# A change to a kernel

A Trainium2 kernel in Tile for eight cores. Each change is traced through the code before it is run; then its result is given, and at the end why.

## The inputs

From the reference program:

~~~python
kernel_name = 'mk_adaln_d1_jaxref_r8_06623f'
~~~

The reference program's inputs, by name, type and shape, before any split over the cores:

~~~text
L0_attn_x: bfloat16 [1, 1024, 256]
L0_attn_norm_w: bfloat16 [256]
L0_attn_wq: bfloat16 [2048, 256]
L0_attn_wk: bfloat16 [2048, 256]
L0_attn_wv: bfloat16 [2048, 256]
L0_attn_wo: bfloat16 [256, 2048]
L0_attn_qA: bfloat16 [16, 256]
L0_attn_qB: bfloat16 [2048, 16]
L0_attn_kA: bfloat16 [16, 256]
L0_attn_kB: bfloat16 [2048, 16]
L0_attn_vA: bfloat16 [16, 256]
L0_attn_vB: bfloat16 [2048, 16]
L0_attn_oA: bfloat16 [16, 2048]
L0_attn_oB: bfloat16 [256, 16]
L0_ffn_gate_w: bfloat16 [8, 256]
L0_ffn_w1: bfloat16 [8, 256, 176]
L0_ffn_w3: bfloat16 [8, 256, 176]
L0_ffn_w2: bfloat16 [8, 176, 256]
L0_ffn_sw1: bfloat16 [256, 352]
L0_ffn_sw3: bfloat16 [256, 352]
L0_ffn_sw2: bfloat16 [352, 256]
L0_c: bfloat16 [1, 256]
L0_wmod: bfloat16 [256, 1536]
~~~

## The kernel

This version passes the check below.

~~~python
import math
import ml_dtypes
import numpy as np
from concourse import bass, mybir
dt = mybir.dt
BF = dt.bfloat16
HF = dt.float16
F32 = dt.float32
ALU = mybir.AluOpType
AF = mybir.ActivationFunctionType
AX = mybir.AxisListType
ALL = ("core_a", "core_b", "hbm")
L = 1024
NT = 8
D = 256
NE, I, SI = 8, 176, 352
EI = NE * I
FI = EI + SI
NCH = 14
NWARM = 15
def input_shard_spec():
    return {
        "L0_attn_x": (None, ALL, None),
        "L0_attn_wq": (ALL, None),
        "L0_attn_wk": (ALL, None),
        "L0_attn_wv": (ALL, None),
        "L0_attn_wo": (None, ALL),
        "L0_attn_qB": (ALL, None),
        "L0_attn_kB": (ALL, None),
        "L0_attn_vB": (ALL, None),
        "L0_attn_oA": (None, ALL),
    }
def _tables():
    theta = (1.0 / 10000.0 ** (np.arange(64, dtype=np.float32) / 64)).astype(np.float32)
    ang = (np.arange(L, dtype=np.float32)[None, :] * theta[:, None]).astype(np.float32)
    rope = np.stack([np.cos(ang), np.sin(ang), -np.sin(ang)], 1)
    rope = np.concatenate([rope, rope], 0)
    p = (np.arange(128) % 64)[:, None]
    c = np.arange(128)[None, :]
    mask = np.where((c <= p + 64) & (c >= p + 1), 0.0, -1e30)
    mask0 = np.where(c >= 64, mask, -1e30)
    b = ml_dtypes.bfloat16
    small = np.concatenate([np.eye(128), mask, mask0], 1).astype(b)
    small = np.concatenate([small.view(np.uint16), np.eye(128).astype(np.float16).view(np.uint16)], 1).view(b)
    sel = np.repeat(np.eye(NE), I, axis=1)
    return rope.astype(np.float16), small, sel.astype(b)
def kernel(tc, ins, outs):
    nc = tc.nc
    out = outs[0]
    g = {k.replace("L0_", "").replace("attn_", "").replace("ffn_", ""): v for k, v in ins.items()}
    rope_np, small_np, sel_np = _tables()
    rope_d = nc.inline_tensor(rope_np, name="rope_tab")
    small_d = nc.inline_tensor(small_np, name="small_tab")
    sel_d = nc.inline_tensor(sel_np, name="sel_tab")
    groups = [list(range(8))]
    from contextlib import ExitStack
    with ExitStack() as st:
        cp = st.enter_context(tc.sbuf_pool(name="cp", bufs=1))
        wk2 = st.enter_context(tc.sbuf_pool(name="wk2", bufs=2))
        wk3 = st.enter_context(tc.sbuf_pool(name="wk3", bufs=3))
        pst = ExitStack()
        ps = pst.enter_context(tc.psum_pool(name="ps", bufs=1))
        def bank(nm):
            return ps.tile([128, 512], F32, name=nm)
        def pair(k):
            return ps.tile([128, 2, 512], F32, name=f"s{k}")
        man = ExitStack()
        man.enter_context(tc.manual_schedule())
        xt = cp.tile([128, D], BF, name="xt")
        ct = cp.tile([128, 2], BF, name="ct")
        wmv = g["wmod"].rearrange("(p k) n -> p k n", k=2)
        wmA = cp.tile([128, 2, 512], BF, name="wmA")
        small = cp.tile([128, 512], BF, name="small")
        ident = small[:, 0:128]
        masks = small[:, 128:384]
        ident16 = small[:, 384:512].bitcast(HF)
        wqkv = cp.tile([128, 3, 2, 256], BF, name="wqkv")
        la = cp.tile([16, 4, 256], BF, name="la")
        lb = cp.tile([128, 8, 16], BF, name="lb")
        nw = cp.tile([128, 2], BF, name="nw")
        wo = cp.tile([128, 2, 256], BF, name="wo")
        wmG = cp.tile([128, 2, 256], BF, name="wmG")
        wmB = cp.tile([128, 2, 768], BF, name="wmB")
        rope = cp.tile([128, 3, L], HF, name="rope")
        gw = cp.tile([8, 256], BF, name="gw")
        sel = cp.tile([128, EI], BF, name="sel")
        gates = cp.tile([128, 128], BF, name="gates")
        w1 = cp.tile([128, 2, FI], BF, name="w1")
        w3 = cp.tile([128, 2, FI], BF, name="w3")
        w2 = cp.tile([128, NCH, 256], BF, name="w2")
        v_al = cp.tile([128, NT, 256], HF, name="v_al")
        v_sh = cp.tile([128, NT, 256], HF, name="v_sh")
        kr = cp.tile([128, 2, 64 + L], HF, name="kr")
        mhalf = cp.tile([128, 1], F32, name="mhalf")
        warm = cp.tile([128, 256], BF, name="warm")
        scr = cp.tile([128, 2], F32, name="scr")
        def ld_w(eng, i, nm):
            eng.dma_start(out=wqkv[:, i], in_=g[nm].rearrange("(h p) i -> p h i", p=128))
        def ld_la(eng, i, nm):
            eng.dma_start(out=la[:, i, :], in_=g[nm][:, :])
        def ld_lb(eng, i, nm):
            eng.dma_start(out=lb[:, 2 * i : 2 * i + 2, :], in_=g[nm].rearrange("(h p) r -> p h r", p=128))
        nc.vector.memset(warm[:].bitcast(F32), 0.0)
        nc.vector.memset(sel[:].bitcast(F32), 0.0)
        nc.gpsimd.memset(mhalf[:], -0.5)
        nc.scalar.dma_start(out=ct[:], in_=g["c"][0].rearrange("(p k) -> p k", k=2))
        nc.sync.dma_start(out=xt[:], in_=g["x"][0])
        nc.sync.dma_start(out=wmA[:], in_=wmv[:, :, 0:512])
        nc.scalar.activation(scr[:, 0:1], mhalf[:], AF.Tanh)
        nc.sync.dma_start(out=small[:], in_=small_d[:, :])
        ld_lb(nc.gpsimd, 0, "qB")
        ld_lb(nc.gpsimd, 1, "kB")
        ld_la(nc.gpsimd, 0, "qA")
        ld_la(nc.gpsimd, 1, "kA")
        ld_w(nc.sync, 0, "wq")
        ld_w(nc.sync, 1, "wk")
        ld_w(nc.sync, 2, "wv")
        nc.sync.dma_start(out=wmG[:], in_=wmv[:, :, 512:768])
        nc.sync.dma_start(out=wo[:], in_=g["wo"].rearrange("(o p) d -> p o d", p=128))
        ld_lb(nc.sync, 3, "oB")
        ld_la(nc.sync, 3, "oA")
        rope_v = rope_d[:, :, :]
        nc.sync.dma_start(out=rope[:, :, 0:512], in_=rope_v[:, :, 0:512])
        h2all = cp.tile([128, 8, 256], HF, name="h2all")
        ag = ExitStack()
        cc = ag.enter_context(tc.collective(replica_groups=groups, shared_outs=[h2all[:]], sems=1))
        nc.vector.memset(v_sh[0:64, 0, :].bitcast(F32), 0.0)
        nc.vector.memset(kr[:, :, 0:64].bitcast(F32), 0.0)
        nc.vector.memset(gates[:].bitcast(F32), 0.0)
        wps = bank("q1")
        wpx = [wps]
        def warm_pe(n):
            for _ in range(n):
                nc.tensor.matmul(wpx[0][:, 0:256], lhsT=warm[:, 0:128], rhs=warm[:, 0:256], start=True, stop=True)
        warm_pe(NWARM)
        def ln_stats(src, nm):
            bs = cp.tile([128, 6], F32, name="bs" + nm)
            nc.vector.bn_stats(bs[:], src)
            mv = cp.tile([128, 2], F32, name="mv" + nm)
            nc.vector.bn_aggr(mv[:], bs[:])
            rs = cp.tile([128, 1], F32, name="rs" + nm)
            nc.gpsimd.tensor_scalar(rs[:], mv[:, 1:2], 1e-5, None, ALU.add)
            nc.gpsimd.tensor_tensor(rs[:], rs[:], mhalf[:], ALU.pow)
            return mv, rs
        mv1, rs1 = ln_stats(xt[:], "1")
        nc.gpsimd.dma_start(out=nw[:], in_=g["norm_w"].rearrange("(c p) -> p c", p=128), allow_slow_non_contiguous=True)
        ld_lb(nc.gpsimd, 2, "vB")
        ld_la(nc.gpsimd, 2, "vA")
        th = cp.tile([128, 2], F32, name="th")
        nc.scalar.activation(th[:], ct[:], AF.Tanh, scale=0.5)
        u32 = cp.tile([128, 2], F32, name="u32")
        nc.vector.scalar_tensor_tensor(u32[:], th[:], 1.0, ct[:], ALU.add, ALU.mult)
        u = cp.tile([128, 2, 2], BF, name="u")
        nc.vector.tensor_scalar(u[:, 0, :], u32[:], 0.5, None, ALU.mult)
        ub = cp.tile([128, 4, 128], BF, name="ub")
        nc.vector.tensor_copy(ub[:, 0:2], u[:, 0, :].unsqueeze(2).to_broadcast([128, 2, 128]))
        sx = [bank("x0"), bank("x1")]
        m_ca, m_sa = bank("q0")[:, 0:256], sx[1][:, 0:256]
        for m, off in ((m_ca, 256), (m_sa, 0)):
            for k in range(2):
                nc.tensor.matmul(m, lhsT=ub[:, k, :], rhs=wmA[:, k, off : off + 256], start=k == 0, stop=k == 1)
        xn1 = cp.tile([128, D], F32, name="xn1")
        nc.vector.tensor_scalar(xn1[:], xt[:], mv1[:, 0:1], rs1[:], ALU.subtract, ALU.mult)
        h1a = cp.tile([128, D], F32, name="h1a")
        nc.vector.scalar_tensor_tensor(h1a[:], m_ca, 1.0, xn1[:], ALU.add, ALU.mult)
        h1h = cp.tile([128, D], HF, name="h1h")
        nc.vector.tensor_tensor(h1h[:], h1a[:], m_sa, ALU.add)
        sq = cp.tile([128, D], F32, name="sq")
        ss = cp.tile([128, 1], F32, name="ss")
        nc.scalar.activation(sq[:], h1h[:], AF.Square, scale=1.0 / math.sqrt(D), accum_out=ss[:])
        sp0, sp1 = pair(0), pair(1)
        lbp = sx[0][0:16, :].bitcast(BF).rearrange("p (s d) -> p s d", s=8)
        lbt = cp.tile([16, 8, 128], HF, name="lbt")
        nws = cp.tile([128, 2, 2], F32, name="nws")
        wT = cp.tile([128, 2, 4, 128], HF, name="wT")
        wps2 = [t[:, 0, :].rearrange("p (m d) -> p m d", m=4) for t in (sp0, sp1)]
        def wslots():
            for i in (1, 0):
                for c in range(2):
                    wpv = wps2[c][:, 2 * i : 2 * i + 2, :].rearrange("p a (h d) -> p a h d", h=2)
                    for h in range(2):
                        yield i, c, h, wpv[:, :, h, :]
        for i, c, h, ov in wslots():
            nc.tensor.matmul(ov, lhsT=wqkv[:, i, h, 128 * c : 128 * c + 128], rhs=ident.rearrange("p (a d) -> p a d", a=2), start=i == 1 and h == 0, stop=False)
        for z in range(4):
            nc.tensor.transpose(lbp[:, z, :], lb[:, z, :], ident)
        nc.scalar.activation(lbt[:, 0:4], lbp[:, 0:4], AF.Copy, scale=1.0 / 16)
        wvp = sp0[:, 1, :].rearrange("p (c f) -> p c f", c=2)
        wop = sp1[:, 1, :].rearrange("p (h o f) -> p h o f", h=2, o=2)
        for c in range(2):
            for h in range(2):
                nc.tensor.matmul(wvp[:, c, 128 * h : 128 * h + 128], lhsT=wqkv[:, 2, h, 128 * c : 128 * c + 128], rhs=ident, start=c == 0 and h == 0, stop=False)
        for h in range(2):
            for o in range(2):
                nc.tensor.matmul(wop[:, h, o, :], lhsT=wo[:, o, 128 * h : 128 * h + 128], rhs=ident, start=h == 0 and o == 0, stop=False)
        wpx[0] = sx[1][:, 256:512]
        warm_pe(7)
        rr = cp.tile([128, 1], F32, name="rr")
        nc.gpsimd.tensor_scalar(rr[:], ss[:], 1e-6, None, ALU.add)
        nc.gpsimd.tensor_tensor(rr[:], rr[:], mhalf[:], ALU.pow)
        diag = cp.tile([128, 128], HF, name="diag")
        nc.vector.tensor_scalar(nws[:, :, 0], nw[:], 1.0 / math.sqrt(128.0), None, ALU.mult)
        nc.vector.tensor_copy(nws[:, :, 1], nw[:])
        nc.vector.tensor_scalar(diag[:], ident16, rr[:], None, ALU.mult)
        h2p = [bank(f"q{c}")[:, 0:128] for c in range(2)]
        mine = cp.tile([128, 256], HF, name="mine")
        for c in range(2):
            nc.tensor.matmul(h2p[c], lhsT=h1h[:, 128 * c : 128 * c + 128], rhs=diag[:], start=True, stop=True)
        for i, c, h, ov in wslots():
            nc.tensor.matmul(ov, lhsT=la[:, i, 128 * c : 128 * c + 128], rhs=lbt[:, 2 * i + h, :].rearrange("p (a d) -> p a d", a=2), start=False, stop=i == 0 and h == 1)
        nc.vector.tensor_copy(mine[:, 0:128], h2p[0])
        nc.scalar.copy(mine[:, 128:256], h2p[1])
        (r1,) = cc.sems
        cc.remote_dma_broadcast_einops(h2all[:], mine[:], remote_sem=r1, repeat="R p f -> S p R f")
        cc.wait_inc(r1, 16, acquire=[h2all[:]])
        ag.close()
        nc.vector.scalar_tensor_tensor(u[:, 1, :], u32[:], 0.5, u[:, 0, :], ALU.mult, ALU.subtract)
        nc.vector.tensor_copy(ub[:, 2:4], u[:, 1, :].unsqueeze(2).to_broadcast([128, 2, 128]))
        for z in range(4, 8):
            nc.tensor.transpose(lbp[:, z, :], lb[:, z, :], ident)
        nc.scalar.activation(wT[:, 0, 2:4, :], wps2[0][:, 2:4, :], AF.Copy, scale=nws[:, 0, 1:2])
        nc.vector.tensor_scalar(wT[:, 1, 2:4, :], wps2[1][:, 2:4, :], nws[:, 1, 1:2], None, ALU.mult)
        nc.scalar.activation(lbt[:, 4:8], lbp[:, 4:8], AF.Copy, scale=1.0 / 16)
        nc.vector.tensor_scalar(wT[:, 1, 0:2, :], wps2[1][:, 0:2, :], nws[:, 1, 0:1], None, ALU.mult)
        nc.scalar.activation(wT[:, 0, 0:2, :], wps2[0][:, 0:2, :], AF.Copy, scale=nws[:, 0, 0:1])
        gt = cp.tile([128, 2, 256], F32, name="gt")
        ga2 = cp.tile([128, 2, 256], F32, name="ga2")
        m_g0 = bank("q0")[:, 0:256]
        for q in range(4):
            nc.tensor.matmul(m_g0, lhsT=ub[:, q, :], rhs=wmG[:, q % 2, :], start=q == 0, stop=q == 3)
        ag_i = nc.vector.tensor_scalar(gt[:, 0], m_g0, 0.0, 2.0, ALU.is_ge, ALU.mult)
        nc.vector.tensor_scalar(gt[:, 0], gt[:, 0], -1.0, None, ALU.add)
        nc.vector.tensor_tensor(ga2[:, 0], gt[:, 0], m_g0, ALU.mult)
        ga = ga2[:, 0]
        nc.vector.scalar_tensor_tensor(ga, ga, 0.25, gt[:, 0], ALU.max, ALU.mult)
        wvT = cp.tile([128, 2, 256], HF, name="wvT")
        woT = cp.tile([128, 2, 256], HF, name="woT")
        for c in range(2):
            for h in range(2):
                nc.tensor.matmul(wvp[:, c, 128 * h : 128 * h + 128], lhsT=la[:, 2, 128 * c : 128 * c + 128], rhs=lbt[:, 4 + h, :], start=False, stop=c == 1 and h == 1)
        for h in range(2):
            for o in range(2):
                nc.tensor.matmul(wop[:, h, o, :], lhsT=la[:, 3, 128 * h : 128 * h + 128], rhs=lbt[:, 6 + o, :], start=False, stop=h == 1 and o == 1)
        for c in range(2):
            nc.scalar.activation(wvT[:, c, :], wvp[:, c, :], AF.Copy, scale=nws[:, c, 1:2])
        for h in range(2):
            nc.vector.tensor_tensor(woT[:, h, :], wop[:, h].rearrange("p o f -> p (o f)"), ga, ALU.mult)
        h1 = cp.tile([128, D], F32, name="h1")
        nc.vector.tensor_tensor(h1[:], h1a[:], m_sa, ALU.add)
        part = cp.tile([128, NT, 256], HF, name="part")
        T = 256
        NG = L // T
        warm16 = warm[:].bitcast(HF)
        G = {}
        J = {}
        def qk_mm(gi, i):
            qk = bank(f"q{i}")[:].rearrange("p (m t) -> p m t", m=2)
            for m in range(2):
                for c in range(2):
                    nc.tensor.matmul(
                        qk[:, m, :].rearrange("p (r t) -> p r t", t=128),
                        lhsT=wT[:, c, 2 * i + m, :], rhs=h2all[:, 2 * gi : 2 * gi + 2, 128 * c : 128 * c + 128],
                        start=c == 0, stop=c == 1)
            G["p", gi, i] = qk
        def qk_out(gi, i):
            b = wk3.tile([128, 2, T], HF, name=f"qkb{i}")
            nc.scalar.copy(b[:], G["p", gi, i])
            G[gi, i] = b
        def rope_cos(gi, i):
            ts = slice(gi * T, gi * T + T)
            t1 = wk3.tile([128, 2, T], HF, name=f"t1{i}")
            cos = rope[:, 0, ts].unsqueeze(1).to_broadcast([128, 2, T])
            nc.vector.tensor_tensor(t1[:], G[gi, i][:], cos, ALU.mult)
            G["c", gi, i] = t1
        def rope_sin(gi, i, fast=False):
            ts = slice(gi * T, gi * T + T)
            t1 = G["c", gi, i]
            t2 = wk3.tile([128, 2, T], HF, name=f"t2{i}")
            (nc.vector if i or fast else nc.gpsimd).tensor_tensor(t2[:], G[gi, i][:], rope[:, 1:3, ts], ALU.mult)
            if i:
                for a in range(2):
                    eng = nc.vector if fast and a == 0 else nc.gpsimd
                    eng.tensor_tensor(kr[:, a, 64 + gi * T : 64 + gi * T + T], t1[:, a, :], t2[:, 1 - a, :], ALU.add)
            else:
                G[gi] = (t1, t2)
        def v_mm(j0, dst):
            for k in range(2):
                for c in range(2):
                    nc.tensor.matmul(dst[:, 256 * k : 256 * k + 256], lhsT=h2all[:, j0 + k, 128 * c : 128 * c + 128], rhs=wvT[:, c, :], start=c == 0, stop=c == 1)
        def v_out(j0, n, src, eng):
            eng(v_al[:, j0 : j0 + n, :].rearrange("p j f -> p (j f)"), src)
        def v_shift(hf):
            j0 = 4 * hf
            n = 4 if hf == 0 else 3
            nc.sync.dma_start(out=v_sh[64:128, j0 : j0 + 4, :], in_=v_al[0:64, j0 : j0 + 4, :])
            nc.sync.dma_start(out=v_sh[0:64, j0 + 1 : j0 + 1 + n, :], in_=v_al[64:128, j0 : j0 + n, :])
        def scores(j):
            t1, t2 = G[j // 2]
            s = pair(j % 2)
            J[j] = dict(s=s)
            for ph in range(5):
                for sb in range(2):
                    for h in range(2):
                        hs = slice(64 * h, 64 * h + 64)
                        o = s[64 * sb : 64 * sb + 64, h, 0:128]
                        if ph == 0:
                            mk = 128 if (j == 0 and sb == 0) else 0
                            nc.tensor.matmul(o, lhsT=ident[hs, 64 * h : 64 * h + 64], rhs=masks[hs, mk : mk + 128], start=True, stop=False)
                            continue
                        trig, a = divmod(ph - 1, 2)
                        kc = 128 * j + 64 * sb
                        nc.tensor.matmul(
                            o, lhsT=(t1, t2)[trig][hs, a, 128 * (j % 2) + 64 * sb : 128 * (j % 2) + 64 * sb + 64],
                            rhs=kr[hs, a if trig == 0 else 1 - a, kc : kc + 128], start=False, stop=ph == 4)
        def row_max(j):
            J[j]["nm"] = nm = wk3.tile([128, 2], F32, name="nm")
            nc.vector.tensor_reduce(nm[:], J[j]["s"][:, :, 0:128], AX.X, ALU.max, negate=True)
        def exps(j):
            d = J[j]
            d["pb"] = wk3.tile([128, 2, 128], HF, name="pb")
            d["ls"] = wk3.tile([128, 2], F32, name="ls")
            for h in range(2):
                nc.scalar.activation(d["pb"][:, h, :], d["s"][:, h, 0:128], AF.Exp, bias=d["nm"][:, h : h + 1], accum_out=d["ls"][:, h : h + 1])
        def norm(j):
            d = J[j]
            rl = wk3.tile([128, 2], F32, name="rl")
            nc.vector.reciprocal(rl[:], d["ls"][:])
            for h in range(2):
                nc.vector.tensor_scalar(d["pb"][:, h, :], d["pb"][:, h, :], rl[:, h : h + 1], None, ALU.mult)
        def transp(j):
            d = J[j]
            d["x"] = bank(f"x{j % 2}")
            d["pT"] = d["x"][:, 256:384].bitcast(HF).rearrange("p (h q) -> p h q", h=2)
            for h in range(2):
                nc.tensor.transpose(d["pT"][:, h, :], d["pb"][:, h, :], ident16)
        def transp_out(j):
            d = J[j]
            d["pTs"] = wk3.tile([128, 2, 128], HF, name="pTs")
            nc.vector.tensor_copy(d["pTs"][:], d["pT"])
        def pv(j, nd):
            d = J[j]
            d["oT"] = oT = d["x"][:, 0:256].rearrange("p (h q) -> p h q", h=2)
            for h in range(2):
                for sb in range(2):
                    nc.tensor.matmul(oT[:, h, 64 * sb : 64 * sb + 64], lhsT=(v_sh, v_al)[sb][:, j, 128 * h : 128 * h + 128],
                                     rhs=d["pTs"][:, h, 64 * sb : 64 * sb + 64], start=True, stop=True)
            for _ in range(nd):
                nc.tensor.matmul(d["x"][:, 384:512], lhsT=d["pTs"][:, 0, :], rhs=warm16[:, 0:128], start=True, stop=True)
        def pv_out(j):
            d = J[j]
            d["oTs"] = wk3.tile([128, 2, 128], HF, name="oTs")
            nc.scalar.copy(d["oTs"][:], d["oT"])
        def wo_mm(j):
            d = J[j]
            for h in range(2):
                nc.tensor.matmul(d["x"][:, 0:256], lhsT=d["oTs"][:, h, :], rhs=woT[:, h, :], start=h == 0, stop=h == 1)
        def wo_out(j):
            nc.scalar.copy(part[:, j, :], J[j]["x"][:, 0:256])
        rl_i = nc.sync.dma_start(out=rope[:, :, 512:L], in_=rope_v[:, :, 512:L])
        tc.add_manual_dep(rl_i.ins, ag_i.ins.name, mybir.DependencyInfo(mybir.DependencyClass.Sync, mybir.DependencyReason.DATA), reason="behind the all-gather")
        nc.sync.dma_start(out=wmB[:], in_=wmv[:, :, 768:1536])
        nc.sync.dma_start(out=gw[:], in_=g["gate_w"][:, :])
        nc.sync.dma_start(out=sel[0:8, :], in_=sel_d[:, :])
        late = []
        for wt, sh in ((w1, "sw1"), (w3, "sw3")):
            late.append((wt[:, :, EI:FI], g[sh].rearrange("(p c) i -> p c i", c=2)))
        for e0 in (0, 4):
            if e0:
                late.append((w2[:, 11:13, :], g["sw2"][0:256, :].rearrange("(k p) o -> p k o", p=128)))
                late.append((w2[0:96, 13, :], g["sw2"][256:352, :]))
                w2v = g["w2"].rearrange("e i o -> (e i) o").rearrange("(k p) o -> p k o", p=128)
                late.append((w2[:, 0:6, :], w2v[:, 0:6]))
                late.append((w2[:, 6:11, :], w2v[:, 6:11]))
            for wt, ex in ((w1, "w1"), (w3, "w3")):
                for c in range(2):
                    late.append((
                        wt[:, c, e0 * I : (e0 + 4) * I].rearrange("p (e i) -> p e i", e=4),
                        g[ex].rearrange("e (p c) i -> p c e i", c=2)[:, c, e0 : e0 + 4],
                    ))
        def load(n):
            for _ in range(n):
                if late:
                    o, i = late.pop(0)
                    nc.sync.dma_start(out=o, in_=i)
        qk_mm(0, 1)
        qk_mm(0, 0)
        qk_out(0, 1)
        qk_out(0, 0)
        rope_cos(0, 1)
        rope_sin(0, 1, True)
        vp0 = [bank("x0"), bank("x1")]
        for b in range(2):
            v_mm(2 * b, vp0[b])
            v_out(2 * b, 2, vp0[b][:], nc.scalar.copy)
        v_shift(0)
        load(3)
        rope_cos(0, 0)
        rope_sin(0, 0, True)
        qk_mm(1, 1)
        scores(0)
        qk_out(1, 1)
        qk_mm(1, 0)
        row_max(0)
        vp1 = [bank("x0"), bank("x1")]
        for b in range(2):
            v_mm(4 + 2 * b, vp1[b])
        rope_cos(1, 1)
        rope_sin(1, 1)
        sbc = cp.tile([128, 4], F32, name="sbc")
        gwT = cp.tile([128, 2, 8], F32, name="gwT")
        gbh = cp.tile([128, 256], HF, name="gbh")
        w2g = cp.tile([128, NCH, 256], HF, name="w2g")
        xg = cp.tile([128, D], F32, name="xg")
        xgs = cp.tile([128, 2, D], HF, name="xgs")
        id32 = cp.tile([128, 128], F32, name="id32")
        def fold_gb(eng, a, b, rows=128):
            eng.tensor_tensor(w2g[0:rows, a:b, :], w2[0:rows, a:b, :], gbh[0:rows].unsqueeze(1).to_broadcast([rows, b - a, 256]), ALU.mult)
        mg = cp.tile([128, 256], F32, name="mg")
        def side(j):
            if j == 4:
                m_g = bank("q0")[:, 0:256]
                wg = wmB[:, :, 512:768]
                for q in range(4):
                    nc.tensor.matmul(m_g, lhsT=ub[:, q, :], rhs=wg[:, q % 2, :], start=q == 0, stop=q == 3)
                nc.vector.tensor_copy(mg[:], m_g)
                e, a, b = nc.gpsimd, gt[:, 1], ga2[:, 1]
                e.tensor_scalar(a, mg[:], 0.0, 2.0, ALU.is_ge, ALU.mult)
                e.tensor_scalar(a, a, -1.0, None, ALU.add)
                e.tensor_tensor(b, a, mg[:], ALU.mult)
                e.tensor_scalar(b, b, 0.25, None, ALU.max)
                e.tensor_tensor(gbh[:], b, a, ALU.mult)
                e.tensor_tensor(xg[:], h1[:], ga, ALU.mult)
                e.tensor_tensor(xg[:], xg[:], xt[:], ALU.add)
                e.tensor_copy(id32[:], ident)
            elif j == 5:
                m_b = bank("q1")
                for i, off in enumerate((0, 256)):
                    wmb = wmB[:, :, off : off + 256].rearrange("p k (m c) -> p k c m", c=2)
                    for c in range(2):
                        for q in range(4):
                            nc.tensor.matmul(
                                m_b[:, 2 * i + c : 2 * i + c + 1], lhsT=wmb[:, q % 2, c, :], rhs=u[:, q // 2, q % 2 : q % 2 + 1],
                                start=q == 0, stop=q == 3)
                nc.vector.tensor_copy(sbc[:, 0:2], m_b[:, 0:2])
                nc.vector.tensor_scalar(sbc[:, 2:4], m_b[:, 2:4], 1.0, None, ALU.add)
            elif j == 6:
                gwp = bank("q1")[:, 0:16].rearrange("p (c e) -> p c e", c=2)
                gwv = gw[:].rearrange("e (m c) -> e c m", c=2)
                for c in range(2):
                    nc.tensor.matmul(gwp[:, c, :], lhsT=gwv[:, c, :], rhs=small[0:8, 0:8], start=True, stop=True)
                nc.vector.tensor_copy(gwT[:], gwp)
        jobs = {-1: (2, 1), 0: (2, 0), 1: (3, 1), 2: (3, 0)}
        qk_mm(*jobs[-1])
        for j in range(NT + 2):
            if j + 1 < NT:
                scores(j + 1)
            if 1 <= j <= NT:
                transp(j - 1)
            if j < NT:
                exps(j)
            if j == 0:
                qk_out(1, 0)
                v_out(4, 2, vp1[0][:], nc.scalar.copy)
            if j in jobs:
                qk_mm(*jobs[j])
            if j - 1 in jobs:
                qk_out(*jobs[j - 1])
            if j >= 2:
                wo_mm(j - 2)
                wo_out(j - 2)
            if j == 0:
                v_out(6, 2, vp1[1][:], nc.vector.tensor_copy)
                v_shift(1)
                load(99)
                rope_cos(1, 0)
                rope_sin(1, 0)
            if j + 1 < NT:
                row_max(j + 1)
            if 1 <= j <= NT:
                transp_out(j - 1)
                pv(j - 1, 0 if j in jobs else 2)
                pv_out(j - 1)
            if j - 2 in jobs:
                rope_cos(*jobs[j - 2])
                rope_sin(*jobs[j - 2])
            if j < NT:
                norm(j)
            side(j)
        recv = cp.tile([128, 8, 256], HF, name="recv")
        with tc.collective(replica_groups=groups, shared_outs=[recv[:]], sems=1) as cc:
            (r1,) = cc.sems
            cc.remote_dma_broadcast_einops(recv[:], part[:], remote_sem=r1, rearrange="R p S f -> S p R f")
            cc.wait_inc(r1, 16, acquire=[recv[:]])
        pst.close()
        pm = st.enter_context(tc.psum_pool(name="pm", bufs=1))
        def pb1(k):
            return pm.tile([128, 512], F32, name=f"b{k}")
        nc.scalar.activation(scr[:, 1:2], part[:, 7, 255:256], AF.Silu)
        nc.vector.tensor_copy(xgs[:, 0], xg[:])
        nc.vector.tensor_tensor(xgs[:, 1], xg[:], xgs[:, 0], ALU.subtract)
        fold_gb(nc.vector, 0, 6)
        fold_gb(nc.vector, 6, 11)
        wpx[0] = pb1(7)
        warm_pe(10)
        so = pb1(0)[:, 0:256]
        for q in range(2):
            nc.tensor.matmul(so, lhsT=ident16, rhs=xgs[:, q, :], start=q == 0, stop=False)
        for r in range(8):
            nc.tensor.matmul(so, lhsT=ident16, rhs=recv[:, r, :], start=False, stop=r == 7)
        mv2, rs2 = ln_stats(so, "2")
        fold_gb(nc.gpsimd, 11, 13)
        fold_gb(nc.gpsimd, 13, 14, 96)
        x1 = cp.tile([128, D], F32, name="x1")
        nc.scalar.copy(x1[:], so)
        xn = cp.tile([128, D], F32, name="xn")
        nc.vector.tensor_scalar(xn[:], so, mv2[:, 0:1], rs2[:], ALU.subtract, ALU.mult)
        warm_pe(4)
        y = [pb1(5)[:, 0:128], pb1(6)[:, 0:128]]
        for k in range(2):
            nc.tensor.matmul(y[k], lhsT=id32[:], rhs=x1[:, 128 * k : 128 * k + 128], start=True, stop=False)
        warm_pe(7)
        xnp = [pb1(1 + c)[:, 0:128] for c in range(2)]
        for c in range(2):
            nc.tensor.transpose(xnp[c], xn[:].rearrange("p (m c) -> p c m", c=2)[:, c, :], id32[:])
        hT32 = cp.tile([128, 2, 128], F32, name="hT32")
        hTb = cp.tile([128, 2, 128], BF, name="hTb")
        def mod_t(dst, c, act):
            if act:
                nc.scalar.activation(dst[:, c, :], xnp[c], AF.Identity, bias=sbc[:, c : c + 1], scale=sbc[:, 2 + c : 3 + c])
            else:
                nc.vector.tensor_scalar(dst[:, c, :], xnp[c], sbc[:, 2 + c : 3 + c], sbc[:, c : c + 1], ALU.mult, ALU.add)
        mod_t(hTb, 0, True)
        mod_t(hTb, 1, False)
        mod_t(hT32, 0, False)
        mod_t(hT32, 1, True)
        hid = cp.tile([128, NCH, 128], BF, name="hid")
        order = [[11, 12, 13], [0, 1, 2, 3], [4, 5, 6, 7], [8, 9, 10]]
        def cw(ch):
            return min(128, FI - 128 * ch)
        def up(chs, w, b):
            dst = pb1((3, 0)[b] if w is w1 else (4, 2)[b])[:].rearrange("p (k t) -> p k t", k=4)
            for k, ch in enumerate(chs):
                for c in range(2):
                    nc.tensor.matmul(dst[0 : cw(ch), k, :], lhsT=w[:, c, 128 * ch : 128 * ch + cw(ch)], rhs=hTb[:, c, :], start=c == 0, stop=c == 1)
            return dst
        def segs(chs):
            n = len(chs)
            return [(0, n, 128)] if chs[-1] != 13 else [(0, n - 1, 128), (n - 1, n, 96)]
        def silu(chs, hp):
            sh = wk2.tile([128, 4, 128], BF, name="sh")
            for a, b, pn in segs(chs):
                nc.scalar.activation(sh[0:pn, a:b, :], hp[0:pn, a:b, :], AF.Silu)
            return sh
        wbs = cp.tile([128, 11, 128], BF, name="wbs")
        def bcast(chs):
            n = len(chs)
            wb = pb1(7 if chs[0] != 4 else 1)[:].rearrange("p (k t) -> p k t", k=4)
            for k, ch in enumerate(chs):
                nc.tensor.matmul(wb[:, k, :], lhsT=sel[:, 128 * ch : 128 * ch + 128], rhs=gT[:], start=True, stop=True)
            nc.scalar.copy(wbs[:, chs[0] : chs[0] + n, :], wb[:, 0:n, :])
        def glu(chs, sh, gp, eng=nc.vector):
            n = len(chs)
            if chs[0] >= 11:
                for a, b, pn in segs(chs):
                    nc.vector.tensor_tensor(hid[0:pn, chs[0] + a : chs[0] + b, :], sh[0:pn, a:b, :], gp[0:pn, a:b, :], ALU.mult)
                return
            hg = wk2.tile([128, 4, 128], BF, name="hg")
            nc.vector.tensor_tensor(hg[:, 0:n, :], sh[:, 0:n, :], gp[:, 0:n, :], ALU.mult)
            eng.tensor_tensor(hid[:, chs[0] : chs[0] + n, :], hg[:, 0:n, :], wbs[:, chs[0] : chs[0] + n, :], ALU.mult)
        def down(chs):
            for ch in chs:
                for k in range(2):
                    nc.tensor.matmul(y[k], lhsT=hid[0 : cw(ch), ch, :], rhs=w2g[0 : cw(ch), ch, 128 * k : 128 * k + 128], start=False, stop=ch == 10)
        hp0 = up(order[0], w1, 0)
        sh0 = silu(order[0], hp0)
        lg = pb1(1)[:, 0:8]
        for c in range(2):
            nc.tensor.matmul(lg, lhsT=hT32[:, c, :], rhs=gwT[:, c, :], start=c == 0, stop=c == 1)
        gp0 = up(order[0], w3, 0)
        v8 = cp.tile([128, 8], F32, name="v8")
        nc.vector.max(v8[:], lg)
        dv = cp.tile([128, 1], F32, name="dv")
        nc.vector.tensor_tensor(dv[:], v8[:, 0:1], v8[:, 1:2], ALU.subtract)
        tg = cp.tile([128, 1], F32, name="tg")
        nc.scalar.activation(tg[:], dv[:], AF.Tanh, scale=0.5)
        q1 = cp.tile([128, 8], F32, name="q1")
        nc.vector.tensor_scalar(q1[:], lg, v8[:, 0:1], -0.5, ALU.is_ge, ALU.add)
        m2 = cp.tile([128, 8], F32, name="m2")
        nc.vector.tensor_scalar(m2[:], lg, v8[:, 1:2], None, ALU.is_ge)
        g1 = cp.tile([128, 8], F32, name="g1")
        nc.vector.tensor_scalar(g1[:], q1[:], tg[:], 0.5, ALU.mult, ALU.add)
        nc.vector.tensor_tensor(gates[:, 0:8], g1[:], m2[:], ALU.mult)
        hp1 = up(order[1], w1, 1)
        sh1 = silu(order[1], hp1)
        gp1 = up(order[1], w3, 1)
        gTp = pb1(1)[:, 0:64].bitcast(BF)
        nc.tensor.transpose(gTp, gates[:], ident)
        gT = cp.tile([128, 128], BF, name="gT")
        nc.vector.tensor_copy(gT[:], gTp)
        glu(order[0], sh0, gp0)
        bcast(order[1])
        bcast(order[2])
        hp2 = up(order[2], w1, 0)
        sh2 = silu(order[2], hp2)
        glu(order[1], sh1, gp1, nc.gpsimd)
        gp2 = up(order[2], w3, 0)
        bcast(order[3])
        hp3 = up(order[3], w1, 1)
        sh3 = silu(order[3], hp3)
        glu(order[2], sh2, gp2)
        gp3 = up(order[3], w3, 1)
        down(order[0])
        glu(order[3], sh3, gp3)
        down(order[2])
        down(order[1])
        down(order[3])
        ob = cp.tile([128, D], BF, name="ob")
        nc.vector.tensor_copy(ob[:, 0:128], y[0])
        nc.scalar.copy(ob[:, 128:256], y[1])
        oall = cp.tile([128, 8, 256], BF, name="oall")
        ov = out[0].rearrange("(r p) f -> p r f", p=128)
        with tc.collective(replica_groups=groups, shared_outs=[oall[:]], sems=2) as cc:
            halves = [slice(0, 64), slice(64, 128)]
            for r1, hs in zip(cc.sems, halves):
                cc.remote_dma_broadcast_einops(oall[hs], ob[hs], remote_sem=r1, repeat="R p f -> S p R f")
            for r1, hs in zip(cc.sems, halves):
                cc.wait_inc(r1, 16, acquire=[oall[hs]])
                nc.sync.dma_start(out=ov[hs], in_=oall[hs])
        man.close()
~~~

## The check

Each version is built for the chip and then run in the instruction-level simulator with its race detector on. The run must end, and the outputs must be finite and agree with the reference within bounds. A version can fail by a data race, a semaphore race, a deadlock, NaN or inf, wrong values, a read of memory that it has not written, or a refusal by the build. The simulator fills memory that was never written with NaN and refuses most reads of bytes that still belong to an earlier tile. Tile gives a tile its slot at its first write; tiles of one tag take their slots in the order in which the code first writes them, while other ready work may be reordered; a deadlock over slots is found when the kernel is built.

## Change 1, to the kernel above

~~~diff
--- before.py
+++ after.py
@@ -62,8 +62,9 @@
         ps = pst.enter_context(tc.psum_pool(name="ps", bufs=1))
         def bank(nm):
             return ps.tile([128, 512], F32, name=nm)
+        pairs = [ps.tile([128, 2, 512], F32, name=f"s{k}") for k in range(2)]
         def pair(k):
-            return ps.tile([128, 2, 512], F32, name=f"s{k}")
+            return pairs[k]
         man = ExitStack()
         man.enter_context(tc.manual_schedule())
         xt = cp.tile([128, D], BF, name="xt")
@@ -228,11 +229,12 @@
         m_g0 = bank("q0")[:, 0:256]
         for q in range(4):
             nc.tensor.matmul(m_g0, lhsT=ub[:, q, :], rhs=wmG[:, q % 2, :], start=q == 0, stop=q == 3)
-        ag_i = nc.vector.tensor_scalar(gt[:, 0], m_g0, 0.0, 2.0, ALU.is_ge, ALU.mult)
-        nc.vector.tensor_scalar(gt[:, 0], gt[:, 0], -1.0, None, ALU.add)
-        nc.vector.tensor_tensor(ga2[:, 0], gt[:, 0], m_g0, ALU.mult)
+        h1 = cp.tile([128, D], F32, name="h1")
+        ag_i = nc.vector.tensor_tensor(h1[:], h1a[:], m_sa, ALU.add)
+        nc.vector.tensor_scalar(gt[:, 0], m_g0, 0.0, 0.5, ALU.is_ge, ALU.subtract)
         ga = ga2[:, 0]
-        nc.vector.scalar_tensor_tensor(ga, ga, 0.25, gt[:, 0], ALU.max, ALU.mult)
+        nc.vector.scalar_tensor_tensor(ga, m_g0, 4.0, gt[:, 0], ALU.mult, ALU.mult)
+        nc.vector.scalar_tensor_tensor(ga, ga, 0.5, gt[:, 0], ALU.max, ALU.mult)
         wvT = cp.tile([128, 2, 256], HF, name="wvT")
         woT = cp.tile([128, 2, 256], HF, name="woT")
         for c in range(2):
@@ -245,8 +247,6 @@
             nc.scalar.activation(wvT[:, c, :], wvp[:, c, :], AF.Copy, scale=nws[:, c, 1:2])
         for h in range(2):
             nc.vector.tensor_tensor(woT[:, h, :], wop[:, h].rearrange("p o f -> p (o f)"), ga, ALU.mult)
-        h1 = cp.tile([128, D], F32, name="h1")
-        nc.vector.tensor_tensor(h1[:], h1a[:], m_sa, ALU.add)
         part = cp.tile([128, NT, 256], HF, name="part")
         T = 256
         NG = L // T
@@ -276,7 +276,7 @@
             ts = slice(gi * T, gi * T + T)
             t1 = G["c", gi, i]
             t2 = wk3.tile([128, 2, T], HF, name=f"t2{i}")
-            (nc.vector if i or fast else nc.gpsimd).tensor_tensor(t2[:], G[gi, i][:], rope[:, 1:3, ts], ALU.mult)
+            nc.vector.tensor_tensor(t2[:], G[gi, i][:], rope[:, 1:3, ts], ALU.mult)
             if i:
                 for a in range(2):
                     eng = nc.vector if fast and a == 0 else nc.gpsimd
@@ -329,23 +329,21 @@
                 nc.vector.tensor_scalar(d["pb"][:, h, :], d["pb"][:, h, :], rl[:, h : h + 1], None, ALU.mult)
         def transp(j):
             d = J[j]
-            d["x"] = bank(f"x{j % 2}")
-            d["pT"] = d["x"][:, 256:384].bitcast(HF).rearrange("p (h q) -> p h q", h=2)
+            d["pT"] = d["s"][:, 0, 256:384].bitcast(HF).rearrange("p (h q) -> p h q", h=2)
             for h in range(2):
                 nc.tensor.transpose(d["pT"][:, h, :], d["pb"][:, h, :], ident16)
         def transp_out(j):
             d = J[j]
             d["pTs"] = wk3.tile([128, 2, 128], HF, name="pTs")
             nc.vector.tensor_copy(d["pTs"][:], d["pT"])
-        def pv(j, nd):
+        def pv(j):
             d = J[j]
+            d["x"] = bank(f"x{j % 2}")
             d["oT"] = oT = d["x"][:, 0:256].rearrange("p (h q) -> p h q", h=2)
             for h in range(2):
                 for sb in range(2):
                     nc.tensor.matmul(oT[:, h, 64 * sb : 64 * sb + 64], lhsT=(v_sh, v_al)[sb][:, j, 128 * h : 128 * h + 128],
                                      rhs=d["pTs"][:, h, 64 * sb : 64 * sb + 64], start=True, stop=True)
-            for _ in range(nd):
-                nc.tensor.matmul(d["x"][:, 384:512], lhsT=d["pTs"][:, 0, :], rhs=warm16[:, 0:128], start=True, stop=True)
         def pv_out(j):
             d = J[j]
             d["oTs"] = wk3.tile([128, 2, 128], HF, name="oTs")
@@ -353,9 +351,9 @@
         def wo_mm(j):
             d = J[j]
             for h in range(2):
-                nc.tensor.matmul(d["x"][:, 0:256], lhsT=d["oTs"][:, h, :], rhs=woT[:, h, :], start=h == 0, stop=h == 1)
+                nc.tensor.matmul(d["x"][:, 256:512], lhsT=d["oTs"][:, h, :], rhs=woT[:, h, :], start=h == 0, stop=h == 1)
         def wo_out(j):
-            nc.scalar.copy(part[:, j, :], J[j]["x"][:, 0:256])
+            nc.scalar.copy(part[:, j, :], J[j]["x"][:, 256:512])
         rl_i = nc.sync.dma_start(out=rope[:, :, 512:L], in_=rope_v[:, :, 512:L])
         tc.add_manual_dep(rl_i.ins, ag_i.ins.name, mybir.DependencyInfo(mybir.DependencyClass.Sync, mybir.DependencyReason.DATA), reason="behind the all-gather")
         nc.sync.dma_start(out=wmB[:], in_=wmv[:, :, 768:1536])
@@ -417,22 +415,21 @@
             eng.tensor_tensor(w2g[0:rows, a:b, :], w2[0:rows, a:b, :], gbh[0:rows].unsqueeze(1).to_broadcast([rows, b - a, 256]), ALU.mult)
         mg = cp.tile([128, 256], F32, name="mg")
         def side(j):
-            if j == 4:
+            if j == 3:
                 m_g = bank("q0")[:, 0:256]
                 wg = wmB[:, :, 512:768]
                 for q in range(4):
                     nc.tensor.matmul(m_g, lhsT=ub[:, q, :], rhs=wg[:, q % 2, :], start=q == 0, stop=q == 3)
                 nc.vector.tensor_copy(mg[:], m_g)
                 e, a, b = nc.gpsimd, gt[:, 1], ga2[:, 1]
-                e.tensor_scalar(a, mg[:], 0.0, 2.0, ALU.is_ge, ALU.mult)
-                e.tensor_scalar(a, a, -1.0, None, ALU.add)
+                e.tensor_scalar(a, mg[:], 0.0, 0.5, ALU.is_ge, ALU.subtract)
                 e.tensor_tensor(b, a, mg[:], ALU.mult)
-                e.tensor_scalar(b, b, 0.25, None, ALU.max)
+                e.tensor_scalar(b, b, 0.125, 4.0, ALU.max, ALU.mult)
                 e.tensor_tensor(gbh[:], b, a, ALU.mult)
                 e.tensor_tensor(xg[:], h1[:], ga, ALU.mult)
                 e.tensor_tensor(xg[:], xg[:], xt[:], ALU.add)
                 e.tensor_copy(id32[:], ident)
-            elif j == 5:
+            elif j == 4:
                 m_b = bank("q1")
                 for i, off in enumerate((0, 256)):
                     wmb = wmB[:, :, off : off + 256].rearrange("p k (m c) -> p k c m", c=2)
@@ -443,7 +440,7 @@
                                 start=q == 0, stop=q == 3)
                 nc.vector.tensor_copy(sbc[:, 0:2], m_b[:, 0:2])
                 nc.vector.tensor_scalar(sbc[:, 2:4], m_b[:, 2:4], 1.0, None, ALU.add)
-            elif j == 6:
+            elif j == 5:
                 gwp = bank("q1")[:, 0:16].rearrange("p (c e) -> p c e", c=2)
                 gwv = gw[:].rearrange("e (m c) -> e c m", c=2)
                 for c in range(2):
@@ -451,7 +448,7 @@
                 nc.vector.tensor_copy(gwT[:], gwp)
         jobs = {-1: (2, 1), 0: (2, 0), 1: (3, 1), 2: (3, 0)}
         qk_mm(*jobs[-1])
-        for j in range(NT + 2):
+        for j in range(NT + 3):
             if j + 1 < NT:
                 scores(j + 1)
             if 1 <= j <= NT:
@@ -465,21 +462,22 @@
                 qk_mm(*jobs[j])
             if j - 1 in jobs:
                 qk_out(*jobs[j - 1])
-            if j >= 2:
-                wo_mm(j - 2)
-                wo_out(j - 2)
             if j == 0:
                 v_out(6, 2, vp1[1][:], nc.vector.tensor_copy)
                 v_shift(1)
                 load(99)
                 rope_cos(1, 0)
                 rope_sin(1, 0)
+            if 2 <= j <= NT + 1:
+                pv(j - 2)
+                pv_out(j - 2)
+            if j >= 3:
+                wo_mm(j - 3)
+                wo_out(j - 3)
             if j + 1 < NT:
                 row_max(j + 1)
             if 1 <= j <= NT:
                 transp_out(j - 1)
-                pv(j - 1, 0 if j in jobs else 2)
-                pv_out(j - 1)
             if j - 2 in jobs:
                 rope_cos(*jobs[j - 2])
                 rope_sin(*jobs[j - 2])
~~~

### Trace

1. The diff, hunk by hunk.
   - `pairs` holds two tiles `s0`, `s1`, made once. `pair(k)` returns the same tile each time.
   - Attention gate: `h1` is computed earlier and becomes `ag_i`. `gt` and `ga` use a ±0.5 formula.
   - The old `h1` lines go.
   - `rope_sin`: `t2` is always on VectorE.
   - `transp` puts `pT` in `d["s"][:, 0, 256:384]`. `pv` makes the `x` bank and drops the dummy matmuls.
   - `wo_mm`/`wo_out` use `x[:, 256:512]`.
   - `side` runs at j = 3, 4, 5 with a ±0.5 FFN gate.
   - The loop runs to `NT + 3`; `pv` goes to trip j+2 and `wo` to trip j+3.

2. PSUM space: `q0`, `q1`, `x0`, `x1` take one bank each, and `s0`, `s1` two each, so 8 banks as before. The pair tiles now live until their last accesses, in the loop, and no other tag wants their slots. `pm` opens after that close.

3. Does one long-lived pair tile mix setup data with scores? Setup writes `sp0`/`sp1` in `wps2`, `wvp`, `wop`. The readers are the `wT`, `wvT` and `woT` instructions, all written before `scores(0)`. They touch the same tile object, so the write-after-read edges come from its access history instead of from a release. Score groups open with `start=True`, so old bits do not matter.

4. `pT` sharing a bank with scores, by trips.
   - j=0: `scores(1)` fills s1 columns 0:128; `exps(0)` reads s0.
   - j=1: `scores(2)` writes s0 columns 0:128, after `exps(0)`. Then `transp(0)` writes s0 bank 0, columns 256:384. `exps(1)` reads s1; `row_max(2)` reads s0 0:128; `transp_out(0)` reads s0 256:384.
   - j=2: `scores(3)` on s1, `transp(1)` on s1, `exps(2)` on s0.
   - j=3: `scores(4)` rewrites s0; `transp_out(0)` was read in trip 1.
   - j=8: no scores; `transp(7)` uses s1, whose scores 7 were consumed by `exps(7)` in trip 7.

   The two-byte transpose clears the bank's written bits, as the Trainium skill's PSUM page states. Does this break an open accumulation? `scores(j+1)` finishes all five phases before `transp(j-1)`, and that page says matmuls start and complete in program order. Clearing touches bits and not data, so 0:128 survives for `row_max` and `exps`. The next score group starts over with `start=True`.

5. Alignment and width: 128 fp32 words bitcast to 256 halves, viewed as `(h q)` with h=2. Each transpose writes 128 consecutive halves from a 4-byte boundary, an even count. That is the harmless pair form.

6. Bank conflict: can `transp_out(0)` (VectorE, s0) run beside `exps(2)` (ScalarE, s0)? VectorE issues `row_max(2)` and then `transp_out(0)`. `exps(2)` needs only `nm` by data, so the two reads could coincide in bank 0 of s0. Tile serializes any same-bank pair of two engines within one tensor, and both go through the same tile, so an edge is drawn. The same pattern exists where `mod_t` reads `xnp[0]` from both engines. Nor can PE intrude: `scores(4)` overwrites columns that `exps(2)` read, and is ordered behind it.

7. `x` banks. `pv(j-2)` in trip j first-writes `x{j%2}`.
   - j=2: `pv(0)` takes x0; `vp1[0]` was evacuated at j=0 by `v_out(4, ...)`.
   - j=3: `pv(1)` takes x1 (`vp1[1]` was read at j=0), then `wo_mm(0)`, `wo_out(0)` on x0.
   - j=4: `pv(2)` takes x0 again; its last reader, `wo_out(0)`, stands in trip 3. Then `wo_mm(1)` on x1.
   - j=9: `pv(7)` takes x1, freed by `wo_out(5)` in trip 8. j=10: `wo_mm(7)`, `wo_out(7)`.

   Every release precedes the write that needs it, so there is no slot cycle. `part[:, 0..7]` is complete before the collective.

8. `oT` occupies columns 0:256 and `wo` 256:512, each within 512. `wo_mm` with `start` clears the bank's bits, but `oT` is single-shot and already copied by `pv_out`. `wo_out` reads the same 256:512 that `wo_mm` wrote.

9. Rotating SBUF tags of `wk3` have three slots. `pb(j)`: trips j to j+1. `pTs(j)`: written in trip j+1, read by `pv(j)` in trip j+2, and before that trip's `transp_out(j+1)`. `oTs(j)`: written at j+2, read at j+3. At most two live, so three suffice. The `t1`/`t2` schedule is unmoved: `rope_cos(3, 0)` at j=4 reuses the gi=0 slot, last read by `scores(1)` at j=0.

10. `side` moved earlier. j=3 wants `q0`: the last user is `qk_mm(3, 0)` at j=2, read by `qk_out(3, 0)` in trip 3 above `side(3)`. j=4 wants `q1`: `qk_out(3, 1)` ran in trip 2. j=5 reuses `q1` after `sbc` was copied in `side(4)`. `wmB` and `gw` are loaded by DMAs written before the loop; Tile supplies their waits.

11. Arithmetic. With s the sign, `gt` = is_ge − 0.5 = 0.5s. `ga` = 4·m·0.5s = 2|m|; then max(2|m|, 0.5)·0.5s = s·max(|m|, 0.25). Before: gt = s, then max(|m|, 0.25)·s. Equal. The FFN gate: b = 0.5|m|; max(b, 0.125)·4 = max(2|m|, 0.5); times 0.5s gives s·max(|m|, 0.25). Equal too. Operand legality: each VectorE instruction has a single PSUM tensor input (`m_g0` or `m_sa`); the GpSimd ones read `mg`, `gt`, `ga2`, all SBUF.

12. `h1` earlier: `h1a` and `m_sa` were written long before. `warm_pe(7)` wrote only `sx[1][:, 256:512]`, leaving `m_sa` data. `ag_i` is now the `h1` add, still later on VectorE than the `ub` copy but no longer fed by the gate matmul. Does the rope load lose a needed wait? Its destination, columns 512:L, has no earlier user, and readers of gi ≥ 2 wait for that DMA. The edge only delays it, and points backward in program order.

13. Removed work: dummy matmuls wrote 384:512 with no reader, so no wait of substance goes. `warm16` is merely unused. Moving `t2` to VectorE leaves both of its inputs in SBUF at partition 0. `pv` has one remaining call, with one argument, matching its signature.

14. Weighing: no fault was found. The riskiest access is `pT` in the score bank; it is closed by `scores(j + 1)` standing complete before `transp(j - 1)` on PE, and by Tile's same-bank serialization inside one tile for the reads. The forecast is a pass.

Verdict before the run: it passes the check (chance of passing: 86 in 100).

### Result

The version passed the check.

## Why change 1 passed

A near version deadlocked:

~~~text
concourse.bass_interp.DeadlockException: Deadlock detected!
Tile s0_472 (needed by I-473, InstMatmult from kernel.py::307) is waiting for a slot of tag 's0' (without tag= or offset=, a tile's tag is its name) of pool 'ps' (bufs=1); all of that tag's slots are held by s0_354.
If the tiles on a line above must be live at the same time, raise bufs= for their tag or give some of them another tag.
Core 0, ins I-474, InstMatmult from kernel.py::307 deadlocked waiting for instruction I-473, InstMatmult from kernel.py::307 to start in instruction I-474
[cut]
~~~

From that version to this one:

~~~diff
--- before.py
+++ after.py
@@ -63,6 +63,7 @@
         def bank(nm):
             return ps.tile([128, 512], F32, name=nm)
+        pairs = [ps.tile([128, 2, 512], F32, name=f"s{k}") for k in range(2)]
         def pair(k):
-            return ps.tile([128, 2, 512], F32, name=f"s{k}")
+            return pairs[k]
         man = ExitStack()
         man.enter_context(tc.manual_schedule())
~~~

The easiest place to break is `pT`, which `transp` puts in `d["s"][:, 0, 256:384]`, the score tile itself. At j=1 the code issues `scores(2)` and only then `transp(0)`, so `s0` gains a PE write and a VectorE read after the scores that reuse it.

With `return ps.tile([128, 2, 512], F32, name=f"s{k}")`, each `scores(j)` makes a new tile of tag `s0` or `s1`, one slot each. The first matmul of `scores(2)` then needs a slot that is freed only after every accessor of the `scores(0)` tile, `transp(0)` included, and that transpose stands behind it on PE. The message shows the wait, and the code gives the order on PE: `s0_472`, needed by I-473, waits for the slot held by `s0_354`, and I-474 waits for I-473. Counted from the code, 117 tiles and instructions lie between the `pair` calls of `scores(0)` and `scores(2)`, which fits `s0_354` as the `scores(0)` tile and `s0_472` as the `scores(2)` tile.

`pairs = [...]` with `return pairs[k]` makes one tile per tag, so no slot is requested again. What remains are access dependencies: columns 0:128 wait for `exps(0)`, issued in trip 0, and never for `transp(0)`. The rule, that a tile's slot is freed after all its accessors, comes from Tile's release; the message confirms the wait.

On a chip. No chip run of this version is shown, and a pass in the simulator leaves that open.

The trace in hindsight. The forecast was right. Step 3 came nearest the cause: the pair tiles give "write-after-read edges come from its access history instead of from a release". It did not go on to test that a release would have hung PE.

Step 4 has the deciding order, `scores(2)` before `transp(0)`, but uses it only for the written bits. Step 7 rules out a slot cycle for the `x` banks alone. So the risk that the `pairs` line removes was not named, and step 14 credits other lines.

Step 11 is loose: it gives each VectorE instruction a single PSUM input, while the last `ga` instruction reads only SBUF. The pass settles, for the simulator and for this run's inputs, the doubts of step 11 (gate formula) and step 12 (moved `ag_i`). Step 6 (shared bank) rests on Tile's serialization, since the check does not name bank collisions. Step 10 rests on Tile supplying the waits for `wmB` and `gw`.

To carry over. When a change adds a late access to a one-slot rotating tile, check whether that access is issued on the same in-order engine after the next tile's first write. If so, and that order is pinned, as `tc.manual_schedule()` pins it here, the build deadlocks unless, for example, the tag gets another slot, the access moves ahead of that write, or, as here where all 8 banks are taken, the tile is allocated once and reused, with ordering left to its access history.
